# A change to a kernel

A Trainium2 kernel in Tile for eight cores. Each change is traced through the code before it is run; then its result is given, and at the end why.

## The inputs

From the reference program:

~~~python
kernel_name = 'mk_early_fusion_d1_tok_img768_r4_eb64e7'
~~~

The reference program's inputs, by name, type and shape, before any split over the cores:

~~~text
x: bfloat16 [32, 3, 64, 64]
txt: bfloat16 [32, 128, 192]
L0_tok_ln_gamma: bfloat16 [3840]
L0_tok_ln_beta: bfloat16 [3840]
L0_tok_W: bfloat16 [3840, 192]
L0_tok_b: bfloat16 [192]
L0_attn_W_Q: bfloat16 [12, 192, 64]
L0_attn_W_K: bfloat16 [12, 192, 64]
L0_attn_W_V: bfloat16 [12, 192, 64]
L0_attn_W_O: bfloat16 [768, 192]
L0_ffn_Wr: bfloat16 [192, 8]
L0_ffn_w1: bfloat16 [8, 192, 768]
L0_ffn_b1: bfloat16 [8, 768]
L0_ffn_w2: bfloat16 [8, 768, 192]
L0_ffn_b2: bfloat16 [8, 192]
~~~

## The kernel

This version passes the check below. Lines that stand in the diff are not repeated here, as marked.

~~~python
import numpy as np
# ... lines 2 to 14 stand in the diff
PAIRS = 6
# ... lines 16 to 32 stand in the diff
            wm[t, 0, :] = 0
        if (t // 4) % 4 == 3:
            wm[t, 17, :] = 0
        if t % 4 == 0:
# ... lines 37 to 72 stand in the diff
        sb = es.enter_context(tc.sbuf_pool(name="sb", bufs=1))
        wk = es.enter_context(tc.sbuf_pool(name="wk", bufs=2))
        pA = es.enter_context(tc.psum_pool(name="pA", bufs=2))
# ... lines 76 to 164 stand in the diff
                cnt_ev[0] += 1
                eng = "v" if cnt_ev[0] % 2 else "s"
            if eng == "v":
# ... lines 168 to 191 stand in the diff
        V.tensor_scalar(csum[:], csum[:], 1.0 / 768, None, ALU.mult)
        tps = pA.tile([128, 2, 16, 64], BF, tag="a")
        offs = [(1, 1), (1, 0), (1, 2), (0, 1), (2, 1)]
# ... lines 195 to 201 stand in the diff
                    T.transpose(tps[:, hf, s * 3 + c, :], Tw[:, s, c, 8 * hf:8 * hf + 8, :].rearrange("p a b -> p (a b)"), ident[0:64, 0:64])
# ... lines 203 to 231 stand in the diff
        V.scalar_tensor_tensor(mom[:, 2:3], mom[:, 1:2], 1e-5, mom[:, 2:3], ALU.add, ALU.subtract)
# ... lines 233 to 288 stand in the diff
                t = 3 * g + i
                for b in range(4):
                    for p in range(2):
                        pr = slice(64 * p, 64 * p + 64)
                        T.matmul(ps[32 * b:32 * b + 32, p, i, :], kT[pr, t, 4, 32 * b:32 * b + 32], qT[pr, t, b, :], start=True, stop=True)
            S.activation(PX[:, 3 * g:3 * g + 3].rearrange("p t u q -> p u t q"), ps[:, :, 0:3, :], ACTF.Exp, scale=0.125, bias=padbias)
        for g in range(2):
            ps = pA.tile([128, 2, 4, 128], F32, tag="a")
            for i in range(3):
                t = 3 * g + i
                for p in range(2):
# ... lines 300 to 308 stand in the diff
                o = ps[:, hd // 6, (hd % 6) * 65:(hd % 6) * 65 + 65]
                l = PT[:, hd // 2, hd % 2, b, :] if b < 4 else PI[:, hd // 2, hd % 2, :]
                T.matmul(o, l, Vt[:, b, hd, :], start=(hd % 6 == 0), stop=(b == 4), skip_group_check=True)
            if b < 4:
                for hd in range(NH):
                    o = ps[:, hd // 6, (hd % 6) * 65:(hd % 6) * 65 + 65]
                    pr = slice(32 * b, 32 * b + 32)
                    T.matmul(o, PX[pr, hd // 2, hd % 2, :], Vt[pr, 4, hd, :], start=False, stop=True, skip_group_check=True, tile_position=(32 * b, 0))
# ... lines 317 to 344 stand in the diff
        ix = sb.tile([128, 5, 8], U32, name="ix")
        for t in range(5):
            V.max(mx[:, t, :], lg[:, t, :])
        for t in range(5):
# ... lines 349 to 420 stand in the diff
            for t in range(5):
                T.matmul(wps[q4:q4 + 32, 8 + e // 4:9 + e // 4], Or[:, t, e, :], cwb[:, t, e:e + 1], start=False, stop=(t == 4), skip_group_check=True)
# ... lines 423 to 429 stand in the diff
        for j in range(4):
            V.tensor_tensor(offx[:, j], repv, bm[:, j, :].unsqueeze(1).to_broadcast([128, 8, 32]), ALU.mult)
        V.tensor_reduce(off[:], offx[:], AX.X, ALU.add)
        o2 = sb.tile([128, 4, 8], F32, name="o2")
        V.tensor_tensor(o2[:], off[:], cnt[:].rearrange("p (j e) -> p j e", j=4), ALU.add)
        V.tensor_scalar(o2[:], o2[:], float(CAPACITY), None, ALU.min)
        V.tensor_scalar(off[:], off[:], float(CAPACITY), None, ALU.min)
        V.tensor_tensor(o2[:], o2[:], off[:], ALU.subtract)
        nk = sb.tile([128, 8], F32, name="nk")
        V.tensor_reduce(nk[:], o2[:].rearrange("p j e -> p e j"), AX.X, ALU.add)
        nkr = sb.tile([128, 2, 5], F32, name="nkr")
        V.tensor_tensor(nkr[:, :, 0:4], nk[:].rearrange("p (g e) -> p g e", g=2), sel4.unsqueeze(1).to_broadcast([128, 2, 4]), ALU.mult)
        V.tensor_reduce(nkr[:, :, 4], nkr[:, :, 0:4], AX.X, ALU.add)
# ... lines 443 to 480 stand in the diff
            for e in range(10):
                T.matmul(fp[:], OT[:, e, t, :], Y[:, e, :], start=(e == 0), stop=(e == 9))
            V.tensor_tensor(fin[:, t, :], fp[:], h[:, t, :], ALU.add)
# ... lines 484 to 492 stand in the diff
~~~

## The check

Each version is built for the chip and then run in the instruction-level simulator with its race detector on. The run must end, and the outputs must be finite and agree with the reference within bounds. A version can fail by a data race, a semaphore race, a deadlock, NaN or inf, wrong values, a read of memory that it has not written, or a refusal by the build. The simulator fills memory that was never written with NaN and refuses most reads of bytes that still belong to an earlier tile. Tile gives a tile its slot at its first write; tiles of one tag take their slots in the order in which the code first writes them, while other ready work may be reordered; a deadlock over slots is found when the kernel is built. The race detector takes semaphore waits and drains, with what follows from them, as order. Queue order serves between TensorE's matmuls and transposes, except in the row-tile case below; on another engine it does not order a compute instruction's write after an earlier compute instruction's read, whatever the distance. It also counts as data races, when nothing orders them, two engines on one PSUM bank and 32-partition quadrant, reads included; two matmuls from different row tiles of one tiling mode into one bank and quadrant; and two Pool instructions in which different Q7 cores both read or both write the same 16 partitions, the cores being counted from each operand's start partition. A wait on an engine's compute instruction covers its earlier compute instructions. Most reads of SBUF or PSUM bytes last written under another tensor's name are refused, padding included.

## Change 1, to the kernel above

~~~diff
--- before.py
+++ after.py
@@ -2,13 +2,14 @@
 import concourse.bass as bass
 import concourse.tile as tile
 from concourse import mybir
+from concourse.libnrt import get_dma_mask_from_physical, logical_to_physical_core_id
 F32 = mybir.dt.float32
 BF = mybir.dt.bfloat16
+FH = mybir.dt.float16
 U32 = mybir.dt.uint32
 ALU = mybir.AluOpType
 ACTF = mybir.ActivationFunctionType
 AX = mybir.AxisListType
-R = 8
 C = 160
 CAPACITY = 864
 NH = 12
@@ -16,17 +17,18 @@
 def input_shard_spec():
     return {}
 def _consts():
+    import ml_dtypes
     p = np.arange(128)
+    b, i = p // 32, p % 32
     ident = np.eye(128)
-    tri = (p[:, None] <= p[None, :]).astype(np.float64)
+    s = 4 * (p % 32) + p // 32
+    causal = (s[:, None] <= s[None, :]).astype(np.float64)
     strict = (p[:, None] < p[None, :]).astype(np.float64)
-    imgmask = tri * (p[:, None] // 32 == p[None, :] // 32)
-    step = np.concatenate([np.zeros((128, 128)), np.ones((128, 128))], 1)
+    imgmask = ((p[:, None] <= p[None, :]) & (b[:, None] == b[None, :])).astype(np.float64)
+    m_le = (b[:, None] <= b[None, :]).astype(np.float64)
+    m_lt = (b[:, None] < b[None, :]).astype(np.float64)
     ones = np.ones((128, 128))
     iota = np.tile(np.arange(C), (128, 1))
-    blk = np.zeros((128, 4, 128))
-    for b in range(4):
-        blk[32 * b:32 * b + 16, b, :] = 1
     wm = np.ones((128, 18, 18))
     for t in range(64):
         if (t // 4) % 4 == 0:
@@ -37,36 +39,38 @@
             wm[t, :, 0] = 0
         if t % 4 == 3:
             wm[t, :, 17] = 0
-    cb = np.concatenate([ident, tri, strict, imgmask, step, ones, iota, blk.reshape(128, 512), wm.reshape(128, 324)], 1)
-    import ml_dtypes
-    cb = cb.astype(ml_dtypes.bfloat16)
-    f = np.zeros((128, 512), np.float32)
-    f[:, 0] = np.where(p % 32 < 16, 0.0, -30000.0)
-    f[:, 1] = (p % 32 < 16)
-    f[:, 2] = p
-    f[:, 3] = 128 + p % 32
-    f[:, 4] = -0.5
-    f[:, 8:16] = np.arange(8)
-    f[:, 16:20] = (p[:, None] // 32 == np.arange(4)[None, :])
-    f[64, 128:192] = 1
-    f[65:67, 192:256] = 1
+    ch = np.concatenate([ident, iota], 1).astype(np.float16)
+    cb = np.concatenate([ident, causal, imgmask, strict, m_le, m_lt, ones, wm.reshape(128, 324)], 1).astype(ml_dtypes.bfloat16)
+    cs = np.zeros((128, 24), np.float32)
+    cs[:, 0] = np.where(i < 16, 0.0, -30000.0)
+    cs[:, 1] = (i < 16)
+    cs[:, 2] = p
+    cs[:, 3] = 128 + i
+    cs[:, 4] = -0.5
+    cs[:, 8:16] = np.arange(8)
+    cs[:, 16:20] = (b[:, None] == np.arange(4)[None, :])
+    ce = np.zeros((67, 384), np.float32)
+    ce[64, 0:64] = 1
+    ce[65:67, 64:128] = 1
     for t in range(64):
-        f[t, 256 + (t // 16) * 32 + t % 16] = 1
-    f[:, 384:512] = 1
+        ce[t, 128 + (t // 16) * 32 + t % 16] = 1
+    ce[0, 256:384] = 1
     bm = np.zeros((8, 4, 8, 4), np.float32)
     for r in range(8):
         for j in range(4):
             for r2 in range(8):
                 for j2 in range(4):
                     bm[r, j, r2, j2] = (j2 * 8 + r2) < (j * 8 + r)
-    return cb, f, bm.reshape(8, 128)
+    return ch, cb, cs, ce, bm.reshape(8, 128)
 def kernel(tc, ins, outs):
     nc = tc.nc
     out = outs[0]
     V, S, G, T = nc.vector, nc.scalar, nc.gpsimd, nc.tensor
-    cb_np, cf_np, bm_np = _consts()
+    ch_np, cb_np, cs_np, ce_np, bm_np = _consts()
+    ch_d = nc.inline_tensor(ch_np, name="cht")
     cb_d = nc.inline_tensor(cb_np, name="cbt")
-    cf_d = nc.inline_tensor(cf_np, name="cft")
+    cs_d = nc.inline_tensor(cs_np, name="cst")
+    ce_d = nc.inline_tensor(ce_np, name="cet")
     bm_d = nc.inline_tensor(bm_np, name="bmt")
     from contextlib import ExitStack
     with ExitStack() as es:
@@ -76,89 +80,107 @@
         pB = es.enter_context(tc.psum_pool(name="pB", bufs=4))
         ecm = tc.sbuf_pool(name="early", bufs=1)
         early = ecm.__enter__()
-        pid = nc.sync.partition_id()
-        txt_sb = sb.tile([128, 4, 192], BF, name="txt_sb")
-        nc.sync.dma_start(out=txt_sb[:], in_=ins["txt"].rearrange("(j r) s d -> r s j d", r=8)[bass.ds(pid, 1)].rearrange("r s j d -> (r s) j d"))
         D = early.tile([16, 3 * 18 * 64 + 2], BF, name="D")
-        G.memset(D[:], 0.0)
-        for j in range(4):
-            xb = ins["x"].rearrange("b c h w -> b (c h w)")[bass.ds(pid + 8 * j, 1), :]
-            for hp0, n, rs, nr in {0: ((0, 1, 1, 17), (1, 3, 0, 18)), 3: ((3, 1, 0, 17), (0, 3, 0, 18))}.get(j, ((0, 4, 0, 18),)):
-                dst = D[4 * j + hp0:4 * j + hp0 + n, 1:1 + 3456].rearrange("p (c k) -> p c k", c=3)[:, :, rs * 64:rs * 64 + nr * 64]
-                src = bass.AP(tensor=xb.tensor, offset=xb.offset + (16 * hp0 - 1 + rs) * 64, ap=[[1024, n], [4096, 3], [1, nr * 64]])
-                nc.sync.dma_start(out=dst, in_=src)
-        cb = sb.tile([128, cb_np.shape[1]], BF, name="cb")
-        nc.scalar.dma_start(out=cb[:], in_=cb_d[:])
-        cf = sb.tile([128, 512], F32, name="cf")
-        nc.scalar.dma_start(out=cf[:], in_=cf_d[:])
-        bm = sb.tile([128, 4, 32], F32, name="bm")
-        nc.sync.dma_start(out=bm[:], in_=bm_d[bass.ds(pid, 1), :].to_broadcast([128, 128]))
-        ident = cb[:, 0:128]
-        tri = cb[:, 128:256]
-        strict = cb[:, 256:384]
-        imgmask = cb[:, 384:512]
-        step = cb[:, 512:768]
-        onesb = cb[:, 768:896]
-        iota = cb[:, 896:896 + C]
-        blk = cb[:, 896 + C:896 + C + 512].rearrange("p (b m) -> p b m", b=4)
-        wmask = cb[0:64, 896 + C + 512:896 + C + 512 + 324]
-        padbias = cf[:, 0:1]
-        valid = cf[:, 1:2]
-        iota_p = cf[:, 2:3]
-        iota_r = cf[:, 3:4]
-        mhalf = cf[:, 4:5]
-        iota8 = cf[:, 8:16]
-        sel4 = cf[:, 16:20]
-        wqk0, wqk1 = [], []
+        V.memset(D[:], 0.0)
+        Wq = [[], []]
         for nm in ("Q", "K", "V"):
             a = sb.tile([128, 12, 64], BF, name="w0" + nm)
-            b = sb.tile([64, 12, 64], BF, name="w1" + nm)
+            b = sb.tile([128, 12, 64], BF, name="w1" + nm)
+            V.memset(b[64:128], 0.0)
+            Wq[0].append(a)
+            Wq[1].append(b)
+        def load_w(i, nm):
             src = ins["L0_attn_W_" + nm].rearrange("h m k -> m h k")
-            nc.scalar.dma_start(out=a[:], in_=src[0:128])
-            nc.scalar.dma_start(out=b[:], in_=src[128:192])
-            wqk0.append(a)
-            wqk1.append(b)
-        tW = early.tile([128, 2, 15, 192], BF, name="tW")
-        nc.sync.dma_start(out=tW[:], in_=ins["L0_tok_W"].rearrange("(h p c) d -> p h c d", h=2, p=128))
+            nc.scalar.dma_start(out=Wq[0][i][:], in_=src[0:128])
+            nc.scalar.dma_start(out=Wq[1][i][0:64], in_=src[128:192])
+        with tc.manual_schedule(engines={mybir.EngineType.SP}):
+            pid = nc.sync.partition_id()
+            txt_sb = sb.tile([128, 4, 192], BF, name="txt_sb")
+            nc.sync.dma_start(out=txt_sb[:].rearrange("p k d -> p (k d)"), in_=ins["txt"].rearrange("(j r) (i k) d -> r j i (k d)", r=8, k=4)[bass.ds(pid, 1)].rearrange("r j i f -> (r j) i f"))
+            for j in range(4):
+                xb = ins["x"].rearrange("b c h w -> b (c h w)")[bass.ds(pid + 8 * j, 1), :]
+                for hp0, n, rs, nr in {0: ((0, 1, 1, 17), (1, 3, 0, 18)), 3: ((3, 1, 0, 17), (0, 3, 0, 18))}.get(j, ((0, 4, 0, 18),)):
+                    dst = D[4 * j + hp0:4 * j + hp0 + n, 1:1 + 3456].rearrange("p (c k) -> p c k", c=3)[:, :, rs * 64:rs * 64 + nr * 64]
+                    src = bass.AP(tensor=xb.tensor, offset=xb.offset + (16 * hp0 - 1 + rs) * 64, ap=[[1024, n], [4096, 3], [1, nr * 64]])
+                    nc.sync.dma_start(out=dst, in_=src)
+            Tt = early.tile([64, 3, 18, 18], BF, name="Tt")
+            for wp in range(4):
+                d0 = D[:]
+                src = bass.AP(tensor=d0.tensor, offset=d0.offset + 16 * wp, ap=[d0.ap[0], [64, 54], [1, 18]])
+                nc.sync.dma_start(out=Tt[wp:64:4].rearrange("p c r w -> p (c r) w"), in_=src)
+            tW = early.tile([128, 2, 15, 192], BF, name="tW")
+            nc.sync.dma_start(out=tW[:], in_=ins["L0_tok_W"].rearrange("(h p c) d -> p h c d", h=2, p=128))
+            bm = sb.tile([128, 4, 32], F32, name="bm")
+            nc.sync.dma_start(out=bm[:], in_=bm_d[bass.ds(pid, 1), :].to_broadcast([128, 128]))
+            wo = sb.tile([128, 3, 2, 192], BF, name="wo")
+            nc.sync.dma_start(out=wo[:], in_=ins["L0_attn_W_O"].rearrange("(t p k) d -> p t k d", p=128, k=2))
+            w1a = sb.tile([128, 8, 768], BF, name="w1a")
+            w1b = sb.tile([128, 8, 768], BF, name="w1b")
+            w2 = sb.tile([128, 8, 3, 2, 192], BF, name="w2")
+            w1v = ins["L0_ffn_w1"].rearrange("e d h -> d e h")
+            w2v = ins["L0_ffn_w2"].rearrange("e (t p k) d -> p (e t) k d", p=128, k=2)
+            G.memset(w1b[64:128], 0.0)
+            for q in range(2):
+                es_ = slice(4 * q, 4 * q + 4)
+                nc.sync.dma_start(out=w1a[:, es_], in_=w1v[0:128, es_])
+                nc.sync.dma_start(out=w1b[0:64, es_], in_=w1v[128:192, es_])
+                nc.sync.dma_start(out=w2[:, es_].rearrange("p e t k d -> p (e t) (k d)"), in_=w2v[:, 12 * q:12 * q + 12].rearrange("p x k d -> p x (k d)"))
+        cs = sb.tile([128, 24], F32, name="cs")
+        ch = sb.tile([128, ch_np.shape[1]], FH, name="ch")
+        cb = sb.tile([128, cb_np.shape[1]], BF, name="cb")
+        ce = sb.tile([67, 384], F32, name="ce")
+        G.dma_start(out=cs[:], in_=cs_d[:])
+        G.dma_start(out=ch[:], in_=ch_d[:])
+        load_w(0, "Q")
+        load_w(1, "K")
+        nc.scalar.dma_start(out=cb[:], in_=cb_d[:])
+        load_w(2, "V")
         gb = early.tile([128, 2, 30], BF, name="gb")
         for i, nm in enumerate(("L0_tok_ln_gamma", "L0_tok_ln_beta")):
-            nc.sync.dma_start(out=gb[:, i, :].rearrange("p (h c) -> p h c", h=2), in_=ins[nm].rearrange("(h p c) -> p h c", h=2, p=128))
-        wo = sb.tile([128, 6, 192], BF, name="wo")
-        nc.scalar.dma_start(out=wo[:], in_=ins["L0_attn_W_O"].rearrange("(t p) d -> p t d", p=128))
+            G.dma_start(out=gb[:, i, :].rearrange("p (h c) -> p h c", h=2), in_=ins[nm].rearrange("(h p c) -> p h c", h=2, p=128))
+        G.dma_start(out=ce[:], in_=ce_d[:])
+        Asb = sb.tile([67, 192], F32, name="Asb")
+        G.dma_start(out=Asb[66:67], in_=ins["L0_tok_b"].rearrange("(o d) -> o d", o=1))
         wr0 = sb.tile([128, 8], BF, name="wr0")
-        wr1 = sb.tile([64, 8], BF, name="wr1")
-        nc.scalar.dma_start(out=wr0[:], in_=ins["L0_ffn_Wr"][0:128])
-        nc.scalar.dma_start(out=wr1[:], in_=ins["L0_ffn_Wr"][128:192])
-        w1a = sb.tile([128, 8, 768], BF, name="w1a")
-        w1b = sb.tile([65, 8, 768], BF, name="w1b")
-        w2 = sb.tile([128, 8, 6, 192], BF, name="w2")
+        wr1 = sb.tile([128, 8], BF, name="wr1")
+        G.memset(wr1[64:128], 0.0)
+        G.dma_start(out=wr0[:], in_=ins["L0_ffn_Wr"][0:128])
+        G.dma_start(out=wr1[0:64], in_=ins["L0_ffn_Wr"][128:192])
         b2 = sb.tile([1, 8, 192], BF, name="b2")
-        w1v = ins["L0_ffn_w1"].rearrange("e d h -> d e h")
-        w2v = ins["L0_ffn_w2"].rearrange("e (t p) d -> p e t d", p=128)
-        nc.sync.dma_start(out=w1b[64:65], in_=ins["L0_ffn_b1"].rearrange("(o e) h -> o e h", o=1))
-        nc.sync.dma_start(out=b2[:], in_=ins["L0_ffn_b2"].rearrange("(o e) d -> o e d", o=1))
-        for q in range(2):
-            es_ = slice(4 * q, 4 * q + 4)
-            nc.sync.dma_start(out=w1a[:, es_], in_=w1v[0:128, es_])
-            nc.sync.dma_start(out=w1b[0:64, es_], in_=w1v[128:192, es_])
-            nc.sync.dma_start(out=w2[:, es_], in_=w2v[:, es_])
+        G.dma_start(out=w1b[64:65], in_=ins["L0_ffn_b1"].rearrange("(o e) h -> o e h", o=1))
+        G.dma_start(out=b2[:], in_=ins["L0_ffn_b2"].rearrange("(o e) d -> o e d", o=1))
+        identh = ch[:, 0:128]
+        iota = ch[:, 128:128 + C]
+        ident, causal, imgmask, strict, m_le, m_lt, onesb = [cb[:, 128 * i:128 * i + 128] for i in range(7)]
+        wmask = cb[0:64, 896:896 + 324]
+        padbias = cs[:, 0:1]
+        valid = cs[:, 1:2]
+        iota_p = cs[:, 2:3]
+        iota_r = cs[:, 3:4]
+        mhalf = cs[:, 4:5]
+        iota8 = cs[:, 8:16]
+        sel4 = cs[:, 16:20]
         h = sb.tile([128, 5, 192], F32, name="h")
-        X1 = sb.tile([128, 5, 192], BF, name="X1")
-        X2 = sb.tile([128, 5, 193], BF, name="X2")
+        X1 = sb.tile([128, 5, 256], FH, name="X1")
+        X2 = sb.tile([128, 5, 256], FH, name="X2")
+        G.memset(X1[:, :, 192:256], 0.0)
+        G.memset(X2[:, :, 192:256], 0.0)
         G.memset(X2[:, :, 192:193], 1.0)
-        def layernorm(src, dst, tag):
-            n = src.shape[1]
+        def ln_stats(src, n, tag):
             st = wk.tile([128, n, 6], F32, tag="lnst" + tag)
             mv = wk.tile([128, n, 2], F32, tag="lnmv" + tag)
             rs = wk.tile([128, n], F32, tag="lnrs" + tag)
             for i in range(n):
-                V.bn_stats(st[:, i, :], src[:, i, :])
-            for i in range(n):
+                V.bn_stats(st[:, i, :], src[i])
                 V.bn_aggr(mv[:, i, :], st[:, i, :])
             G.tensor_scalar(rs[:], mv[:, :, 1], 1e-5, None, ALU.add)
             G.tensor_tensor(rs[:], rs[:], mhalf.to_broadcast([128, n]), ALU.pow)
+            return mv, rs
+        def layernorm(src, dst, tag):
+            n = len(src)
+            mv, rs = ln_stats(src, n, tag)
             for i in range(n):
-                V.tensor_scalar(dst[:, i, :], src[:, i, :], mv[:, i, 0:1], rs[:, i:i + 1], ALU.subtract, ALU.mult)
+                V.tensor_scalar(dst[i], src[i], mv[:, i, 0:1], rs[:, i:i + 1], ALU.subtract, ALU.mult)
         cnt_ev = [0]
         def evac(o, i, eng=None):
             if eng is None:
@@ -168,24 +190,15 @@
                 V.tensor_copy(o, i)
             else:
                 S.activation(o, i, ACTF.Copy)
-        xT0 = sb.tile([128, 5, 128], BF, name="xT0")
-        xT1 = sb.tile([64, 5, 128], BF, name="xT1")
-        def transposes(src, t, d0, d1):
-            ps = pB.tile([128, 2, 128], BF, tag="b")
-            T.transpose(ps[:, 0, :], src[:, t, 0:128], ident)
-            T.transpose(ps[0:64, 1, :], src[:, t, 128:192], ident)
-            evac(d0[:, t, :], ps[:, 0, :])
-            evac(d1[:, t, :], ps[0:64, 1, :])
-        layernorm(txt_sb, X1, "t")
-        for t in range(4):
-            transposes(X1, t, xT0, xT1)
-        Tt = early.tile([64, 3, 18, 18], BF, name="Tt")
-        for wp in range(4):
-            d0 = D[:]
-            src = bass.AP(tensor=d0.tensor, offset=d0.offset + 16 * wp, ap=[d0.ap[0], [64, 54], [1, 18]])
-            tt = Tt[:]
-            dst = Tt[wp:64:4].rearrange("p c r w -> p (c r) w")
-            (nc.sync, nc.gpsimd)[wp % 2].dma_start(out=dst, in_=src)
+        xT = sb.tile([128, 2, 5, 128], FH, name="xT")
+        def xpose_text(src, k):
+            ps = pB.tile([128, 2, 4, 32], FH, tag="b")
+            for u in range(2):
+                T.transpose(ps[:, u].rearrange("p b i -> p (b i)"), src[:, k, 128 * u:128 * u + 128], identh)
+            evac(xT[:, :, 0:4, 32 * k:32 * k + 32], ps[:])
+        layernorm([txt_sb[:, k, :] for k in range(4)], [X1[:, k, 0:192] for k in range(4)], "t")
+        for k in range(4):
+            xpose_text(X1, k)
         V.tensor_tensor(Tt[:], Tt[:], wmask.unsqueeze(1).to_broadcast([64, 3, 324]).rearrange("p c (r w) -> p c r w", r=18), ALU.mult)
         csum = early.tile([64, 1], F32, name="csum")
         V.tensor_reduce(csum[:], Tt[:, :, 1:17, 1:17], AX.XYZ, ALU.add)
@@ -195,7 +208,7 @@
         Tw = early.tile([64, 5, 3, 16, 16], BF, name="Tw")
         for s in range(5):
             r0, c0 = offs[s]
-            (V, G)[s % 2].tensor_scalar(Tw[:, s], Tt[:, :, r0:r0 + 16, c0:c0 + 16], csum[:], None, ALU.subtract)
+            V.tensor_scalar(Tw[:, s], Tt[:, :, r0:r0 + 16, c0:c0 + 16], csum[:], None, ALU.subtract)
         for hf in range(2):
             for s in range(5):
                 for c in range(3):
@@ -203,29 +216,25 @@
         tT = early.tile([128, 2, 15, 64], BF, name="tT")
         t2 = early.tile([128, 2, 15, 64], BF, name="t2")
         tG = early.tile([128, 2, 15, 66], BF, name="tG")
+        S.activation(t2[:], tps[:, :, 0:15, :], ACTF.Square)
         S.activation(tT[:], tps[:, :, 0:15, :], ACTF.Copy)
-        S.activation(t2[:], tps[:, :, 0:15, :], ACTF.Square)
         gv = gb[:, 0, :].rearrange("p (h c) -> p h c", h=2)
-        V.tensor_tensor(tG[:, :, :, 0:64], tT[:], gv.unsqueeze(3).to_broadcast([128, 2, 15, 64]), ALU.mult)
+        V.tensor_tensor(tG[:, :, :, 0:64], tps[:, :, 0:15, :], gv.unsqueeze(3).to_broadcast([128, 2, 15, 64]), ALU.mult)
         V.tensor_copy(tG[:, :, :, 64:66], gb[:].rearrange("p i (h c) -> p h c i", h=2))
         ims = pB.tile([64, 2], F32, tag="b")
-        k = 0
-        for src, col in ((tT, 0), (t2, 1)):
-            for hf in range(2):
-                for c5 in range(15):
-                    T.matmul(ims[:, col:col + 1], src[:, hf, c5, :], onesb[:, 0:1], start=(k == 0), stop=(k == 59), skip_group_check=True)
-                    k += 1
         Aps = pB.tile([66, 192], F32, tag="b")
         k = 0
         for hf in range(2):
             for c5 in range(15):
                 T.matmul(Aps[:], tG[:, hf, c5, :], tW[:, hf, c5, :], start=(k == 0), stop=(k == 29))
                 k += 1
-        Asb = sb.tile([67, 192], F32, name="Asb")
-        brow = sb.tile([67, 192], BF, name="brow")
-        nc.sync.dma_start(out=brow[66:67], in_=ins["L0_tok_b"].rearrange("(o d) -> o d", o=1))
-        V.tensor_copy(Asb[0:66], Aps[:])
-        G.dma_start(out=Asb[66:67], in_=brow[66:67])
+        k = 0
+        for src, col in ((t2, 1), (tT, 0)):
+            for hf in range(2):
+                for c5 in range(15):
+                    T.matmul(ims[:, col:col + 1], src[:, hf, c5, :], onesb[:, 0:1], start=(k == 0), stop=(k == 59), skip_group_check=True)
+                    k += 1
+        S.activation(Asb[0:66], Aps[:], ACTF.Copy)
         mom = sb.tile([64, 4], F32, name="mom")
         V.tensor_scalar(mom[:, 0:2], ims[:], 1.0 / 3840, None, ALU.mult)
         V.tensor_tensor(mom[:, 2:3], mom[:, 0:1], mom[:, 0:1], ALU.mult)
@@ -233,56 +242,58 @@
         G.tensor_tensor(mom[:, 3:4], mom[:, 2:3], mhalf[0:64], ALU.pow)
         V.scalar_tensor_tensor(mom[:, 2:3], mom[:, 0:1], -1.0, mom[:, 3:4], ALU.mult, ALU.mult)
         GBp = pB.tile([64, 2, 192], F32, tag="b")
-        T.matmul(GBp[:, 0, :], cf[0:67, 128:192], Asb[:], start=True, stop=True)
-        T.matmul(GBp[:, 1, :], cf[0:67, 192:256], Asb[:], start=True, stop=True)
+        T.matmul(GBp[:, 0, :], ce[0:67, 0:64], Asb[:], start=True, stop=True)
+        T.matmul(GBp[:, 1, :], ce[0:67, 64:128], Asb[:], start=True, stop=True)
         him = sb.tile([64, 192], F32, name="him")
         V.tensor_scalar(him[:], Asb[0:64], mom[:, 3:4], None, ALU.mult)
         V.scalar_tensor_tensor(him[:], GBp[:, 0, :], mom[:, 2:3], him[:], ALU.mult, ALU.add)
         V.tensor_tensor(him[:], him[:], GBp[:, 1, :], ALU.add)
         hep = pB.tile([128, 192], F32, tag="b")
-        T.matmul(hep[:], cf[0:64, 256:384], him[:], start=True, stop=True)
-        himg = sb.tile([128, 1, 192], F32, name="himg")
-        V.tensor_copy(himg[:, 0, :], hep[:])
-        layernorm(himg, X1[:, 4:5, :], "i")
-        transposes(X1, 4, xT0, xT1)
-        qT = sb.tile([128, 6, 5, 128], BF, name="qT")
-        kT = sb.tile([128, 6, 5, 128], BF, name="kT")
-        Vt = sb.tile([128, 5, 12, 65], BF, name="Vt")
+        T.matmul(hep[:], ce[0:64, 128:256], him[:], start=True, stop=True)
+        himg = sb.tile([128, 192], F32, name="himg")
+        V.tensor_copy(himg[:], hep[:])
+        layernorm([himg[:]], [X1[:, 4, 0:192]], "i")
+        ps = pB.tile([128, 2, 128], FH, tag="b")
+        for u in range(2):
+            T.transpose(ps[:, u], X1[:, 4, 128 * u:128 * u + 128], identh)
+        evac(xT[:, :, 4, :], ps[:], "v")
+        qT = sb.tile([128, 6, 5, 128], FH, name="qT")
+        kT = sb.tile([128, 6, 5, 128], FH, name="kT")
+        Vt = sb.tile([128, 5, 12, 65], FH, name="Vt")
         G.memset(Vt[:, :, :, 64:65], 1.0)
+        PT = sb.tile([128, 6, 2, 4, 128], BF, name="PT")
+        PX = sb.tile([128, 6, 2, 128], BF, name="PX")
+        PI = sb.tile([128, 6, 2, 128], BF, name="PI")
+        def vproj(t):
+            ps = pA.tile([128, 2, 512], F32, tag="a")
+            for hf in range(2):
+                for u in range(2):
+                    T.matmul(ps[:, hf, 0:384], xT[:, u, t, :], Wq[u][2][:, 6 * hf:6 * hf + 6, :], start=(u == 0), stop=(u == 1))
+            evac(Vt[:, t].rearrange("p (u k) c -> p u k c", u=2)[:, :, :, 0:64], ps[:, :, 0:384].rearrange("p u (k c) -> p u k c", c=64))
         for t in range(PAIRS):
             for i, dst in ((0, qT), (1, kT)):
                 ps = pB.tile([128, 4, 128], F32, tag="b")
-                T.matmul(ps[:], wqk0[i][:, 2 * t:2 * t + 2, :], xT0[:, 0:4, :], start=True, stop=False)
-                T.matmul(ps[:], wqk1[i][:, 2 * t:2 * t + 2, :], xT1[:, 0:4, :], start=False, stop=True)
+                for u in range(2):
+                    T.matmul(ps[:], Wq[u][i][:, 2 * t:2 * t + 2, :], xT[:, u, 0:4, :], start=(u == 0), stop=(u == 1))
                 evac(dst[:, t, 0:4, :], ps[:])
-        def vproj(t):
-            ps = pA.tile([128, 2, 512], F32, tag="a")
-            for hf in range(2):
-                T.matmul(ps[:, hf, 0:384], xT0[:, t, :], wqk0[2][:, 6 * hf:6 * hf + 6, :], start=True, stop=False)
-                T.matmul(ps[:, hf, 0:384], xT1[:, t, :], wqk1[2][:, 6 * hf:6 * hf + 6, :], start=False, stop=True)
-            evac(Vt[:, t].rearrange("p (u k) c -> p u k c", u=2)[:, :, :, 0:64], ps[:, :, 0:384].rearrange("p u (k c) -> p u k c", c=64))
+            ps = pA.tile([128, 2, 4, 128], F32, tag="a")
+            for b in range(4):
+                for p in range(2):
+                    pr = slice(64 * p, 64 * p + 64)
+                    T.matmul(ps[:, p, b, :], kT[pr, t, b, :], qT[pr, t, b, :], start=True, stop=True)
+            S.activation(PT[:, t], ps[:], ACTF.Exp, scale=0.125)
+            V.tensor_tensor(PT[:, t], PT[:, t], causal.unsqueeze(1).unsqueeze(1).to_broadcast([128, 2, 4, 128]), ALU.mult)
         for t in range(4):
             vproj(t)
         for i, dst in ((0, qT), (1, kT)):
             ps = pA.tile([128, 2, 4, 128], F32, tag="a")
             for t in range(PAIRS):
                 o = ps[:, t // 4, t % 4, :]
-                T.matmul(o, wqk0[i][:, 2 * t:2 * t + 2, :], xT0[:, 4, :], start=True, stop=False)
-                T.matmul(o, wqk1[i][:, 2 * t:2 * t + 2, :], xT1[:, 4, :], start=False, stop=True)
+                for u in range(2):
+                    T.matmul(o, Wq[u][i][:, 2 * t:2 * t + 2, :], xT[:, u, 4, :], start=(u == 0), stop=(u == 1))
             evac(dst[:, 0:4, 4, :], ps[:, 0, :, :])
             evac(dst[:, 4:6, 4, :], ps[:, 1, 0:2, :])
         vproj(4)
-        PT = sb.tile([128, 6, 2, 4, 128], BF, name="PT")
-        PX = sb.tile([128, 6, 2, 128], BF, name="PX")
-        PI = sb.tile([128, 6, 2, 128], BF, name="PI")
-        for t in range(PAIRS):
-            ps = pA.tile([128, 2, 4, 128], F32, tag="a")
-            for b in range(4):
-                for p in range(2):
-                    pr = slice(64 * p, 64 * p + 64)
-                    T.matmul(ps[:, p, b, :], kT[pr, t, b, :], qT[pr, t, b, :], start=True, stop=True)
-            S.activation(PT[:, t], ps[:], ACTF.Exp, scale=0.125)
-            G.tensor_tensor(PT[:, t], PT[:, t], tri.unsqueeze(1).unsqueeze(1).to_broadcast([128, 2, 4, 128]), ALU.mult)
         for g in range(2):
             ps = pA.tile([128, 2, 4, 128], F32, tag="a")
             for i in range(3):
@@ -300,9 +311,9 @@
                     pr = slice(64 * p, 64 * p + 64)
                     T.matmul(ps[:, p, i, :], kT[pr, t, 4, :], qT[pr, t, 4, :], start=True, stop=True)
             S.activation(PI[:, 3 * g:3 * g + 3].rearrange("p t u q -> p u t q"), ps[:, :, 0:3, :], ACTF.Exp, scale=0.125)
-        G.tensor_tensor(PI[:], PI[:], imgmask.unsqueeze(1).unsqueeze(1).to_broadcast([128, 6, 2, 128]), ALU.mult)
+            V.tensor_tensor(PI[:, 3 * g:3 * g + 3], PI[:, 3 * g:3 * g + 3], imgmask.unsqueeze(1).unsqueeze(1).to_broadcast([128, 3, 2, 128]), ALU.mult)
         zr = sb.tile([128, 5, 12], F32, name="zr")
-        attnT = sb.tile([128, 6, 5, 128], BF, name="attnT")
+        attnT = sb.tile([128, 6, 5, 128], FH, name="attnT")
         for b in range(5):
             ps = pA.tile([128, 2, 512], F32, tag="a")
             for hd in range(NH):
@@ -317,28 +328,33 @@
             pv = ps[:, :, 0:390].rearrange("p u (k c) -> p u k c", c=65)
             zv = zr[:, b, :].rearrange("p (u k) -> p u k", u=2)
             V.reciprocal(zv, pv[:, :, :, 64])
-            at = wk.tile([128, 2, 6, 64], BF, tag="at")
+            at = wk.tile([128, 2, 6, 64], FH, tag="at")
             V.tensor_tensor(at[:], pv[:, :, :, 0:64], zv.unsqueeze(3).to_broadcast([128, 2, 6, 64]), ALU.mult)
-            tp = pB.tile([128, 6, 128], BF, tag="b")
-            atv = at[:].rearrange("p u k c -> p (u k c)")
+            tp = pB.tile([128, 6, 128], FH, tag="b")
+            atv = at[:].rearrange("p u k c -> p (u k c)").rearrange("p (t m k) -> p t k m", t=3, k=2)
             for t in range(6):
-                T.transpose(tp[:, t, :], atv[:, 128 * t:128 * t + 128], ident)
-            evac(attnT[:, :, b, :], tp[:])
+                T.transpose(tp[:, t, :], atv[:, t // 2, t % 2, :], identh)
+            if b < 4:
+                evac(attnT[:, :, 0:4, 32 * b:32 * b + 32], tp[:].rearrange("p t (k i) -> p t k i", k=4))
+            else:
+                evac(attnT[:, :, 4, :], tp[:])
+        x2T = sb.tile([128, 2, 5, 128], FH, name="x2T")
+        lp = pB.tile([128, 5, 8], F32, tag="b")
+        for k in range(5):
             op = pB.tile([128, 192], F32, tag="b")
             for t in range(6):
-                T.matmul(op[:], attnT[:, t, b, :], wo[:, t, :], start=(t == 0), stop=(t == 5))
-            V.tensor_tensor(h[:, b, :], op[:], (txt_sb[:, b, :] if b < 4 else himg[:, 0, :]), ALU.add)
+                T.matmul(op[:], attnT[:, t, k, :], wo[:, t // 2, t % 2, :], start=(t == 0), stop=(t == 5))
+            V.tensor_tensor(h[:, k, :], op[:], (txt_sb[:, k, :] if k < 4 else himg[:]), ALU.add)
+        layernorm([h[:, k, :] for k in range(5)], [X2[:, k, 0:192] for k in range(5)], "2")
+        for k in range(5):
+            ps = pB.tile([128, 2, 128], FH, tag="b")
+            for u in range(2):
+                T.transpose(ps[:, u], X2[:, k, 128 * u:128 * u + 128], identh)
+            evac(x2T[:, :, k, :], ps[:])
+            T.matmul(lp[:, k, :], x2T[:, 0, k, :], wr0[:], start=(k == 0), stop=False, skip_group_check=True)
+            T.matmul(lp[:, k, :], x2T[:, 1, k, :], wr1[:], start=False, stop=(k == 4), skip_group_check=True)
         ecm.__exit__(None, None, None)
         late = es.enter_context(tc.sbuf_pool(name="late", bufs=1, reuse_waits="tile"))
-        layernorm(h, X2[:, :, 0:192], "2")
-        x2T0 = sb.tile([128, 5, 128], BF, name="x2T0")
-        x2T1 = sb.tile([64, 5, 128], BF, name="x2T1")
-        lp = pB.tile([128, 5, 8], F32, tag="b")
-        for t in range(5):
-            transposes(X2, t, x2T0, x2T1)
-        for t in range(5):
-            T.matmul(lp[:, t, :], x2T0[:, t, :], wr0[:], start=True, stop=False)
-            T.matmul(lp[:, t, :], x2T1[:, t, :], wr1[:], start=False, stop=True)
         lg = sb.tile([128, 5, 8], F32, name="lg")
         V.tensor_copy(lg[:], lp[:])
         mx = sb.tile([128, 5, 8], F32, name="mx")
@@ -349,72 +365,87 @@
             V.max_index(ix[:, t, :], mx[:, t, :], lg[:, t, :])
         ixf = sb.tile([128, 5, 2], F32, name="ixf")
         V.tensor_copy(ixf[:], ix[:, :, 0:2])
+        oh = sb.tile([128, 2, 5, 8], F32, name="oh")
+        for i in range(2):
+            V.tensor_tensor(oh[:, i], iota8.unsqueeze(1).to_broadcast([128, 5, 8]), ixf[:, :, i:i + 1].to_broadcast([128, 5, 8]), ALU.is_equal)
+        mf = sb.tile([128, 5, 8], F32, name="mf")
+        V.tensor_tensor(mf[:], oh[:, 0], oh[:, 1], ALU.add)
+        V.tensor_scalar(mf[:, 4, :], mf[:, 4, :], valid, None, ALU.mult)
+        msf = sb.tile([128, 3, 8], F32, name="msf")
+        V.tensor_reduce(msf[:, 0, :], mf[:, 0:4, :].rearrange("p k e -> p e k"), AX.X, ALU.add)
+        msb = sb.tile([128, 2, 8], BF, name="msb")
+        V.tensor_copy(msb[:, 0, :], msf[:, 0, :])
+        V.tensor_copy(msb[:, 1, :], mf[:, 4, :])
+        pps = pB.tile([128, 2, 8], F32, tag="b")
+        T.matmul(pps[:, 0, :], strict, msb[:, 0, :], start=True, stop=False, skip_group_check=True)
+        T.matmul(pps[:, 0, :], m_le, msb[:, 1, :], start=False, stop=True, skip_group_check=True)
+        T.matmul(pps[:, 1, :], strict, msb[:, 1, :], start=False, stop=False, skip_group_check=True)
+        T.matmul(pps[:, 1, :], m_lt, msb[:, 0, :], start=False, stop=True, skip_group_check=True)
+        posm = sb.tile([128, 5, 8], F32, name="posm")
+        V.tensor_scalar(posm[:, 0, :], pps[:, 0, :], 1.0, None, ALU.add)
+        V.tensor_scalar(posm[:, 4, :], pps[:, 1, :], 1.0, None, ALU.add)
+        for k in range(1, 4):
+            V.tensor_tensor(posm[:, k, :], posm[:, k - 1, :], mf[:, k - 1, :], ALU.add)
+        V.tensor_tensor(posm[:], posm[:], mf[:], ALU.mult)
+        V.tensor_scalar(posm[:], posm[:], -1.0, None, ALU.add)
+        V.tensor_tensor(msf[:, 1, :], msf[:, 0, :], mf[:, 4, :], ALU.add)
+        msB = sb.tile([128, 4, 8], BF, name="msB")
+        V.tensor_tensor(msB[:], msf[:, 1, :].unsqueeze(1).to_broadcast([128, 4, 8]), sel4.unsqueeze(2).to_broadcast([128, 4, 8]), ALU.mult)
+        cps = pB.tile([128, 32], F32, tag="b")
+        T.matmul(cps[:], onesb, msB[:].rearrange("p b e -> p (b e)"), start=True, stop=True)
+        cnt = sb.tile([128, 32], F32, name="cnt")
+        V.tensor_copy(cnt[:], cps[:])
+        call = sb.tile([1, 8, 32], F32, name="call")
+        with tc.collective(replica_groups=[list(range(8))], shared_outs=[call[:]], sems=1) as cc:
+            (recv,) = cc.sems
+            inc = cc.remote_dma_broadcast_einops(call[:], cnt[0:1, :], remote_sem=recv, repeat="R p f -> S p R f")
+            cc.wait_inc(recv, inc, acquire=[call[:]])
         pw = sb.tile([128, 5, 3], F32, name="pw")
         V.tensor_tensor(pw[:, :, 0], mx[:, :, 1], mx[:, :, 0], ALU.subtract)
         S.activation(pw[:, :, 0], pw[:, :, 0], ACTF.Exp)
         V.tensor_scalar(pw[:, :, 1], pw[:, :, 0], 1.0, None, ALU.add)
         V.reciprocal(pw[:, :, 1], pw[:, :, 1])
         V.tensor_tensor(pw[:, :, 2], pw[:, :, 0], pw[:, :, 1], ALU.mult)
-        oh = sb.tile([128, 2, 5, 8], F32, name="oh")
-        for i in range(2):
-            V.tensor_tensor(oh[:, i], iota8.unsqueeze(1).to_broadcast([128, 5, 8]), ixf[:, :, i:i + 1].to_broadcast([128, 5, 8]), ALU.is_equal)
-        cw = sb.tile([128, 5, 8], F32, name="cw")
-        cwb = sb.tile([128, 5, 8], BF, name="cwb")
-        tmp = sb.tile([128, 5, 8], F32, name="tmp")
-        mf = sb.tile([128, 5, 8], F32, name="mf")
-        mb = sb.tile([128, 5, 8], BF, name="mb")
-        V.tensor_tensor(cw[:], oh[:, 0], pw[:, :, 1:2].to_broadcast([128, 5, 8]), ALU.mult)
-        V.tensor_tensor(tmp[:], oh[:, 1], pw[:, :, 2:3].to_broadcast([128, 5, 8]), ALU.mult)
-        V.tensor_tensor(cwb[:], cw[:], tmp[:], ALU.add)
-        V.tensor_tensor(mf[:], oh[:, 0], oh[:, 1], ALU.add)
-        V.tensor_scalar(mf[:, 4, :], mf[:, 4, :], valid, None, ALU.mult)
-        V.tensor_copy(mb[:], mf[:])
-        cps = pB.tile([128, 4, 8], F32, tag="b")
-        T.matmul(cps[:], onesb, mb[:, 0:4, :], start=True, stop=False, skip_group_check=True)
-        for b in range(4):
-            T.matmul(cps[:, b, :], blk[:, b, :], mb[:, 4, :], start=False, stop=(b == 3), skip_group_check=True)
-        cnt = sb.tile([128, 32], F32, name="cnt")
-        V.tensor_copy(cnt[:], cps[:].rearrange("p b e -> p (b e)"))
-        call = sb.tile([1, 8, 32], F32, name="call")
-        with tc.collective(replica_groups=[list(range(8))], shared_outs=[call[:]], sems=1) as cc:
-            (recv,) = cc.sems
-            inc = cc.remote_dma_broadcast_einops(call[:], cnt[0:1, :], remote_sem=recv, repeat="R p f -> S p R f")
-            cc.wait_inc(recv, inc, acquire=[call[:]])
-        pps = pB.tile([128, 5, 8], F32, tag="b")
-        for b in range(4):
-            for b2_ in range(b):
-                T.matmul(pps[:, b, :], onesb, mb[:, b2_, :], start=(b2_ == 0), stop=False)
-            T.matmul(pps[:, b, :], strict, mb[:, b, :], start=(b == 0), stop=False)
-            T.matmul(pps[:, b, :], onesb[0:32 * (b + 1), :], mb[0:32 * (b + 1), 4, :], start=False, stop=True)
-        T.matmul(pps[:, 4, :], strict, mb[:, 4, :], start=True, stop=False)
-        for b in range(3):
-            T.matmul(pps[:, 4, :], step[:, 128 - 32 * (b + 1):256 - 32 * (b + 1)], mb[:, b, :], start=False, stop=(b == 2))
-        posm = sb.tile([128, 5, 8], F32, name="posm")
-        V.scalar_tensor_tensor(posm[:], pps[:], 1.0, mf[:], ALU.add, ALU.mult)
-        V.tensor_scalar(posm[:], posm[:], -1.0, None, ALU.add)
-        O = late.tile([128, 5, 8, 128], BF, name="O")
-        Or = late.tile([128, 5, 8, 32], BF, name="Or")
+        cwb = sb.tile([128, 5, 8], FH, name="cwb")
+        V.tensor_tensor(oh[:, 0], oh[:, 0], pw[:, :, 1:2].to_broadcast([128, 5, 8]), ALU.mult)
+        V.tensor_tensor(oh[:, 1], oh[:, 1], pw[:, :, 2:3].to_broadcast([128, 5, 8]), ALU.mult)
+        V.tensor_tensor(cwb[:], oh[:, 0], oh[:, 1], ALU.add)
+        O = late.tile([128, 5, 8, 128], FH, name="O")
+        Or = late.tile([128, 5, 8, 32], FH, name="Or")
+        for e in range(8):
+            for t in range(5):
+                (G if e in (3, 7) else V).tensor_scalar(O[:, t, e, :], iota[:, 0:128], posm[:, t, e:e + 1], None, ALU.is_equal)
         for t in range(5):
-            for e in range(8):
-                V.tensor_scalar(O[:, t, e, :], iota[:, 0:128], posm[:, t, e:e + 1], None, ALU.is_equal)
             V.tensor_tensor(Or[:, t], iota[:, 128:160].unsqueeze(1).to_broadcast([128, 8, 32]), posm[:, t, :].unsqueeze(2).to_broadcast([128, 8, 32]), ALU.is_equal)
-        Xg0 = late.tile([128, 8, C], BF, name="Xg0")
-        Xg1 = late.tile([65, 8, C], BF, name="Xg1")
-        for d, (lo, hi, dst) in enumerate(((0, 128, Xg0), (128, 193, Xg1))):
-            for e0 in (0, 4):
+        Xg = late.tile([128, 2, 8, C], FH, name="Xg")
+        hid = late.tile([128, 8, 6, C], FH, name="hid")
+        for e0 in (0, 4):
+            for d in range(2):
                 ps = pB.tile([128, 4, 128], F32, tag="b")
                 for t in range(5):
-                    T.matmul(ps[0:hi - lo], X2[:, t, lo:hi], O[:, t, e0:e0 + 4, :], start=(t == 0), stop=(t == 4))
-                evac(dst[:, e0:e0 + 4, 0:128], ps[0:hi - lo])
-            ps = pB.tile([128, 8, 32], F32, tag="b")
-            for t in range(5):
-                T.matmul(ps[0:hi - lo], X2[:, t, lo:hi], Or[:, t], start=(t == 0), stop=(t == 4))
-            evac(dst[:, :, 128:160], ps[0:hi - lo])
+                    T.matmul(ps[:], X2[:, t, 128 * d:128 * d + 128], O[:, t, e0:e0 + 4, :], start=(t == 0), stop=(t == 4))
+                evac(Xg[:, d, e0:e0 + 4, 0:128], ps[:])
+            if e0 == 0:
+                for d in range(2):
+                    ps = pB.tile([128, 8, 32], F32, tag="b")
+                    for t in range(5):
+                        T.matmul(ps[:], X2[:, t, 128 * d:128 * d + 128], Or[:, t], start=(t == 0), stop=(t == 4))
+                    evac(Xg[:, d, :, 128:160], ps[:])
+        Y = late.tile([128, 10, 192], FH, name="Y")
+        OT = late.tile([128, 10, 5, 128], FH, name="OT")
+        for e in range(8):
+            ps = pA.tile([128, 2, 512], F32, tag="a")
+            for ht in range(6):
+                o = ps[:, ht // 3, (ht % 3) * C:(ht % 3) * C + C]
+                hs = bass.ds((ht // 2) * 256 + ht % 2, 128, 2)
+                T.matmul(o, w1a[:, e, hs], Xg[:, 0, e, :], start=True, stop=False)
+                T.matmul(o, w1b[:, e, hs], Xg[:, 1, e, :], start=False, stop=True)
+            S.activation(hid[:, e].rearrange("p (u k) c -> p u k c", u=2), ps[:, :, 0:3 * C].rearrange("p u (k c) -> p u k c", c=C), ACTF.Gelu)
         wps = pB.tile([128, 10], F32, tag="b")
         first = True
         for e in range(8):
             for t in range(5):
-                T.matmul(wps[:, e:e + 1], O[:, t, e, 0:128], cwb[:, t, e:e + 1], start=first, stop=False, skip_group_check=True)
+                T.matmul(wps[:, e:e + 1], O[:, t, e, :], cwb[:, t, e:e + 1], start=first, stop=False, skip_group_check=True)
                 first = False
         for e in range(8):
             q4 = 32 * (e % 4)
@@ -423,7 +454,7 @@
         wsl = sb.tile([128, 10], F32, name="wsl")
         V.tensor_copy(wsl[:], wps[:])
         rep = pB.tile([128, 8, 4, 8], F32, tag="b")
-        T.matmul(rep[:].rearrange("p a b c -> p (a b c)"), cf[0:1, 384:512], call[:].rearrange("p a b -> p (a b)"), start=True, stop=True)
+        T.matmul(rep[:].rearrange("p a b c -> p (a b c)"), ce[0:1, 256:384], call[:].rearrange("p a b -> p (a b)"), start=True, stop=True)
         offx = late.tile([128, 4, 8, 32], F32, name="offx")
         off = sb.tile([128, 4, 8], F32, name="off")
         repv = rep[:].rearrange("p r j e -> p e (r j)")
@@ -443,38 +474,29 @@
         wkp = sb.tile([128, 10], F32, name="wkp")
         V.scalar_tensor_tensor(wkp[:, 0:8], nk[:], iota_p, wsl[:, 0:8], ALU.is_gt, ALU.mult)
         V.scalar_tensor_tensor(wkp[:, 8:10], nkr[:, :, 4], iota_r, wsl[:, 8:10], ALU.is_gt, ALU.mult)
-        OT = late.tile([128, 10, 5, 128], BF, name="OT")
-        Yr = pB.tile([128, 2, 192], F32, tag="b")
-        Y = late.tile([128, 10, 192], BF, name="Y")
-        hid = late.tile([128, 8, 6, C], BF, name="hid")
-        for e in range(8):
-            ps = pA.tile([128, 2, 512], F32, tag="a")
-            for ht in range(6):
-                o = ps[:, ht // 3, (ht % 3) * C:(ht % 3) * C + C]
-                T.matmul(o, w1a[:, e, 128 * ht:128 * ht + 128], Xg0[:, e, :], start=True, stop=False)
-                T.matmul(o, w1b[:, e, 128 * ht:128 * ht + 128], Xg1[:, e, :], start=False, stop=True)
-            S.activation(hid[:, e].rearrange("p (u k) c -> p u k c", u=2), ps[:, :, 0:3 * C].rearrange("p u (k c) -> p u k c", c=C), ACTF.Gelu)
         for t in range(5):
             for e0, n in ((0, 8), (8, 2)):
-                tp = pB.tile([128, 8, 128], BF, tag="b")
+                tp = pB.tile([128, 8, 128], FH, tag="b")
                 for e in range(n):
                     src = O[:, t, e, :] if e0 == 0 else Or[:, t, 4 * e:4 * e + 4, :].rearrange("p a b -> p (a b)")
-                    T.transpose(tp[:, e, :], src, ident)
+                    T.transpose(tp[:, e, :], src, identh)
                 evac(OT[:, e0:e0 + n, t, :], tp[:, 0:n, :], "v")
-        for e in range(8):
-            yp = pB.tile([128, 192], F32, tag="b")
-            for ht in range(6):
-                T.matmul(yp[:], hid[:, e, ht, 0:128], w2[:, e, ht, :], start=(ht == 0), stop=False)
-            T.matmul(yp[:], onesb[0:1, :], b2[:, e, :], start=False, stop=True)
-            V.tensor_scalar(Y[:, e, :], yp[:], wkp[:, e:e + 1], None, ALU.mult)
+        for g in range(4):
+            yp = pB.tile([128, 2, 192], F32, tag="b")
+            for i in range(2):
+                e = 2 * g + i
+                for ht in range(6):
+                    T.matmul(yp[:, i, :], hid[:, e, ht, 0:128], w2[:, e, ht // 2, ht % 2, :], start=(ht == 0), stop=False)
+                T.matmul(yp[:, i, :], onesb[0:1, :], b2[:, e, :], start=False, stop=True)
+            V.tensor_tensor(Y[:, 2 * g:2 * g + 2, :], yp[:], wkp[:, 2 * g:2 * g + 2].unsqueeze(2).to_broadcast([128, 2, 192]), ALU.mult)
+        Yr = pB.tile([128, 2, 192], F32, tag="b")
         for e in range(8):
             q4 = 32 * (e % 4)
             o = Yr[q4:q4 + 32, e // 4, :]
             for ht in range(6):
-                T.matmul(o, hid[:, e, ht, 128:160], w2[:, e, ht, :], start=(ht == 0), stop=False)
+                T.matmul(o, hid[:, e, ht, 128:160], w2[:, e, ht // 2, ht % 2, :], start=(ht == 0), stop=False)
             T.matmul(o, onesb[0:1, 0:32], b2[:, e, :], start=False, stop=True, tile_position=(0, q4))
-        for g in range(2):
-            V.tensor_scalar(Y[:, 8 + g, :], Yr[:, g, :], wkp[:, 8 + g:9 + g], None, ALU.mult)
+        V.tensor_tensor(Y[:, 8:10, :], Yr[:], wkp[:, 8:10].unsqueeze(2).to_broadcast([128, 2, 192]), ALU.mult)
         fin = late.tile([128, 5, 192], BF, name="fin")
         for t in range(5):
             fp = pB.tile([128, 192], F32, tag="b")
@@ -484,9 +506,19 @@
         every = late.tile([128, 8, 5, 192], BF, name="every")
         with tc.collective(replica_groups=[list(range(8))], shared_outs=[every[:]], sems=1) as cc:
             (recv,) = cc.sems
-            inc = cc.remote_dma_broadcast_einops(every[:].rearrange("p r t d -> p r (t d)"), fin[:].rearrange("p t d -> p (t d)"), remote_sem=recv, repeat="R p f -> S p R f")
-            cc.wait_inc(recv, inc, acquire=[every[:]])
-        ov = out.rearrange("(j r) s d -> j s r d", r=8)
+            for arm in tc.SwitchCoreId(engines=[mybir.EngineType.Pool], n=512):
+                me = arm.logical % 8
+                base = arm.logical - me
+                phys = [logical_to_physical_core_id(base + r, arm.pa.node_id, trn_type="TRN2") for r in range(8)]
+                total = 0
+                for r in range(8):
+                    mask = get_dma_mask_from_physical(phys[r], phys[0])
+                    total += bin(mask).count("1")
+                    if r == me:
+                        cc.remote_dma(every[:, r].rearrange("p t d -> p (t d)"), fin[:].rearrange("p t d -> p (t d)"), remote_sem=recv, pid=phys[0] % 8, routing_id=arm.pa.rid, dma_engine_mask=mask)
+                if me == 0:
+                    cc.wait_inc(recv, total, acquire=[every[:]])
+        ov = out.rearrange("(j r) s d -> j r s d", r=8)
         for j in range(4):
-            nc.sync.dma_start(out=ov[j, 16:144], in_=every[:, :, j, :])
-            nc.scalar.dma_start(out=ov[j, 0:16], in_=every[32 * j:32 * j + 16, :, 4, :])
+            nc.sync.dma_start(out=ov[j, :, 16:144, :].rearrange("r (i k) d -> i r (k d)", k=4), in_=every[32 * j:32 * j + 32, :, 0:4, :].rearrange("p r k d -> p r (k d)"))
+            nc.scalar.dma_start(out=ov[j, :, 0:16].rearrange("r s d -> s r d"), in_=every[32 * j:32 * j + 16, :, 4, :])
~~~

### Trace

1. The hunks, in order.
 - Constants: new `ch` (fp16), `cb`, `cs`, `ce`; `causal`, `m_le` and `m_lt` replace `tri`, `step` and `blk`.
 - Loads: text becomes 4 consecutive tokens per partition; SP loads move into `manual_schedule`; weights are zero-padded to 256 rows; W_O and w2 get a k=2 interleave.
 - Text transposes go into `xT` (tag "b"); `Tt` loads move to SP.
 - Image tokenizer: reordered reads of `tps`, `ims` and `Aps`; `Asb[66:67]` is loaded by a Pool DMA.
 - Attention: score loop merged with projections; masks move to Vector; fp16 outputs.
 - Router: `lp`, `pps`, `msB`, `cps` and positions rewritten.
 - Experts: `Xg`, strided `hs`, paired `yp`.
 - Final gather: per-core `remote_dma` to one destination; output access patterns changed.

2. Text layout. The source `(j r) (i k) d` puts token 4i+k of batch j on partition 32j+i, slot k. The source has shape [4,32,768] against [128,768]. Are unequal shapes refused? The loaded `bm` takes [128,128] into [128,4,32], the same kind of mismatch with equal counts and order, so the builder matches by elements. Both sides here walk (j,i,f) in one order.

3. `xpose_text`: column 32b+i of slot k goes to `xT[:, :, b, 32k+i]`. `causal` uses s = 4·(p%32)+p//32, which is 4i+k for p = 32k+i. For k=0, i=0 s=0; for k=3, i=31 s=127. The key/query orientation agrees. After attention, `tp` column 32k+i goes to `attnT[:, :, k, 32b+i]`, so `op` for slot k has rows 32b+i, which match `txt_sb[:, k, :]`.

4. Padding. `X1[:, :, 192:256]` is zeroed on Pool and `Wq[1][..][64:128]` on Vector, so the 128-row second half has every byte written. `wr1[64:128]` is zero and `w1b[64:128]` is zeroed before the Pool DMA fills row 64. `X2` column 192 is 1, which lands on that bias row. For `wr1` the 1 meets zero. Tile orders the overlapping writes. This closes.

5. Interleaves. `atv` index is 256t+2m+k; `wo` is `(t p k)`: equal. `hs` starts at 256(ht//2)+ht%2 with step 2; ht=5 ends at 513+254 = 767, inside 768. `w2` uses `(t p k)` with the same split, and q=1 takes rows 12..23 of 24.

6. Tokenizer. `ims`: the first matmul (k=0, column 1) clears the bank's bits; column 0 at k=30 finds clear bits and overwrites. This is the Trainium skill's PSUM idiom: `first_mm` only on the first matmul, with disjoint columns. `tps` is 4096 bytes, two banks, read by Scalar and Vector; Tile serializes same-bank engines. The direct DMA into `Asb[66:67]` casts if the input is bf16; it is issued from Pool, where the skill's DMA page allows casts. Rows 0:66 come from Scalar, so all 67 rows are written.

7. `Tt` loads. The last read ends at 48+53·64+18 = 3458, equal to D's width. D is zeroed by Vector before the x loads. SP's fixed order puts x loads before `Tt`, and nothing D needs stands behind them.

8. Attention PSUM. The p=0 and p=1 row tiles write `ps[:, 0]` and `ps[:, 1]`, different banks. The mask on `PT` has both inputs in SBUF from partition 0. The mixed bf16/fp16 operands are both 2-byte; the Trainium skill does not say that this pair is barred.

9. Slots of "b". Can `lp` block itself? First writes run op0..op4, ps0, lp, ps1..ps4. `lp` holds one of four slots; each `ps` is released after its evacuation, so three slots serve the rest from the free pool. `lp` clears bits at k=0 alone and later k use other columns.

10. Router. A text token's predecessors are all slots on earlier partitions (`strict`), image rows of batches ≤ b (`m_le`), and earlier slots (the k loop). An image token's are earlier image rows and text of batches < b (`m_lt`). `pps[:, 1]` begins without start, on bits cleared by `pps[:, 0]`'s start. bf16 counts are at most 4 or 5, exact. `oh` is overwritten only after `mf` is formed, ordered by Tile. `msf[:, 2]` is never read.

11. Experts. O on Pool for e=3,7 uses SBUF only and starts at partition 0 each time. In `yp`, i=1's start clears bits but not i=0's finished data. `Y` multiplies one PSUM input with one SBUF input.

12. Space in bytes: `sb` about 133,300; `late` 10240+2560+5120+15360+3840+12800+4096+1920+15360 = 71,296; `wk` about 3,800. The sum is about 208,400 against about 212,992. `early` (about 40 KB) lies under `late`. It fits, with about 4.5 KB left for padding.

13. Final gather. `cc.remote_dma(every[:, r]..., pid=phys[0] % 8, ...)` in the arm where r == me sends the core's `fin` to the first core only. `total` sums the popcount of all eight masks, and `if me == 0: cc.wait_inc(recv, total, ...)` waits for that. Core 0's semaphore therefore needs all eight sends, its own included, to reach `total`; a partial set cannot meet it. Output DMAs on core 0 follow the acquire.

14. What do cores 1 to 7 read? Their `every` receives nothing, and the same output DMAs copy it to their `out`. Those bytes would be NaN fill, or an earlier tile's if the address falls on `early`. By first-write order about 55 KB of `late` precedes `every`, beyond the 40 KB of `early`, so plain fill is likelier. Whether that counts depends on whether those cores' outputs are compared; no printed line says. Restricting both destination and wait to core 0 is coherent only if core 0's output is the result.

15. Output patterns: `r (i k) d -> i r (k d)` is [32,8,768], equal to the `every` side; the image part is [16,8,192] on both. Token 4i+k at row 16+4i+k matches the load.

16. Weighing. Layouts, PSUM bits, slots and the semaphore total agree for core 0. The riskiest new access is the read of `every`: on core 0 `cc.wait_inc(recv, total, acquire=[every[:]])` closes it; on the other cores nothing does, which leaves a sizeable chance of NaN or an unwritten read. The forecast leans to a pass.

Verdict before the run: it passes the check (chance of passing: 62 in 100).

### Result

The version read memory that it had not written, or went out of bounds.

~~~text
concourse.bass_interp.WorkerFailure: Worker process crashed during simulation: 2 (exit code 1)
Worker 2 raised RuntimeError: Attempt to read data for sbuf tensor every_1534 (id: 93) accessed memory that's uninitialized
~~~

## Trying a fix

Step 14 found it: the message's Worker 2 is a core with me = 1, so `every` (every_1534) received nothing there, yet the unguarded output DMAs read it. The single-destination gather needs those DMAs confined to the core that receives, me == 0, which keeps the change's purpose.

~~~diff
--- before.py
+++ after.py
@@ -520,5 +520,7 @@
                     cc.wait_inc(recv, total, acquire=[every[:]])
         ov = out.rearrange("(j r) s d -> j r s d", r=8)
-        for j in range(4):
-            nc.sync.dma_start(out=ov[j, :, 16:144, :].rearrange("r (i k) d -> i r (k d)", k=4), in_=every[32 * j:32 * j + 32, :, 0:4, :].rearrange("p r k d -> p r (k d)"))
-            nc.scalar.dma_start(out=ov[j, :, 0:16].rearrange("r s d -> s r d"), in_=every[32 * j:32 * j + 16, :, 4, :])
+        for arm in tc.SwitchCoreId(engines=[mybir.EngineType.SP], n=512):
+            if arm.logical % 8 == 0:
+                for j in range(4):
+                    nc.sync.dma_start(out=ov[j, :, 16:144, :].rearrange("r (i k) d -> i r (k d)", k=4), in_=every[32 * j:32 * j + 32, :, 0:4, :].rearrange("p r k d -> p r (k d)"))
+                    nc.sync.dma_start(out=ov[j, :, 0:16].rearrange("r s d -> s r d"), in_=every[32 * j:32 * j + 16, :, 4, :])
~~~

Only the receiving core now reads `every`, and its reads follow the join, so they wait for the largest announced count. No tile or byte is added. The risks are that the switch may not accept DMAs on SP, that the check may compare or test the outputs of cores 1 to 7, which stay unwritten, and that core 0 may hide a second fault. A pass is somewhat likelier than not. Chance of passing: 60 in 100.

The patched version passed the check.

The run confirms that core 0 has every slice it reads and that the check accepts cores 1 to 7 writing nothing to `out`; it does not show that a user needs core 0's output alone, and the patched version was not run on a chip. The patch cures the fault by skipping the reads. It gives up any output on those seven cores and the scalar queue for the image rows, which now go through `nc.sync`.

## Why change 1 failed

The rule comes from the check's text: a version fails by reading memory that it has not written. The acquire does not help, since `cc.wait_inc`, as called here, executes nothing by itself; it makes that core's later accesses of the buffers in `acquire=` wait for a count, and it delivers no bytes. Before the change, `remote_dma_broadcast_einops` pushed to all eight cores, so the output DMAs of that version, on every core as well, found `every` filled everywhere.

On a chip, by the code, those cores would copy stale bytes to their own `out`, and core 0's data is untouched; only the checker objects, provided core 0's output is the one used (not run).

The trace in hindsight. Step 14 reached the place, then let the verdict rest on "whether those cores' outputs are compared". That was the wrong test for this version: the check refuses the read itself, before any comparison, and the output DMAs stood outside the arms, unconditional on `me`. Comparison mattered only to the patched version, where cores 1 to 7 write no output, and it passed. The step's own arithmetic favoured plain fill: 55,936 bytes of `late` come before `every`, against 39,824 bytes of `early`, which agrees with "uninitialized" in the message.

Step 16 repeated the error by calling this a chance of an unwritten read instead of a certainty on seven cores.

Step 13 is right about core 0's count, but treats `cc.wait_inc` as a wait; it is a declaration that later accesses to `every` honour.

The space sums in step 12 recount correctly. The trace named no second fault, and the patched version's run showed none.

To carry over. When a broadcast becomes a send to one core, list on every other core the later reads of the destination buffer: each needs another writer, local or remote, ordered before it, or must be skipped, whether or not that core's output is compared.
